# A change to a kernel

A Trainium2 kernel in raw Bass. Each change is traced through the code before it is run; then its result is given, and at the end why.

## The inputs

From the reference program:

~~~python
kernel_name = 'mk_conv_attn_hybrid_d4_conv_nchw256_r2_570b21'
~~~

The reference program's inputs, by name, type and shape:

~~~text
x: float32 [4, 128, 32, 32]
L0_conv_Wq: float32 [128, 128]
L0_conv_Wk: float32 [128, 128]
L0_conv_Wv: float32 [128, 128]
L0_conv_bq: float32 [128]
L0_conv_bk: float32 [128]
L0_conv_bv: float32 [128]
L1_conv_dw_w: float32 [3, 128, 1, 3, 3]
L1_conv_dw_b: float32 [3, 128]
L1_conv_pw_w: float32 [3, 384, 128]
L1_conv_pw_b: float32 [3, 384]
L1_conv_pos_w: float32 [3, 128, 1, 3, 3]
L1_conv_pos_b: float32 [3, 128]
L1_conv_fusion_w: float32 [128, 384]
L1_conv_fusion_b: float32 [128]
L2_attn_WQ: float32 [128, 128]
L2_attn_WK: float32 [128, 128]
L2_attn_WV: float32 [128, 128]
L2_ffn_gate_w: float32 [128, 16]
L2_ffn_gate_b: float32 [16]
L2_ffn_w1: float32 [16, 128, 256]
L2_ffn_w2: float32 [16, 128, 256]
L2_ffn_w3: float32 [16, 256, 128]
L3_attn_edge_index: int32 [2, 32768]
L3_attn_edge_attr: float32 [32768, 3]
L3_attn_Wq: float32 [128, 128]
L3_attn_bq: float32 [128]
L3_attn_Wk: float32 [128, 128]
L3_attn_bk: float32 [128]
L3_attn_Wv: float32 [128, 128]
L3_attn_bv: float32 [128]
L3_attn_Wo: float32 [128, 128]
L3_attn_bo: float32 [128]
L3_attn_We: float32 [3, 8]
L3_attn_be: float32 [8]
L3_ffn_router_w: float32 [8, 128]
L3_ffn_w1: float32 [8, 128, 128]
L3_ffn_b1: float32 [8, 128]
L3_ffn_w2: float32 [8, 128, 128]
L3_ffn_b2: float32 [8, 128]
~~~

## The kernel

This version passes the check below. Parts that the changes do not touch are left out, as marked.

~~~python
import struct
from contextlib import ExitStack
import concourse.bass as bass
from concourse import mybir
F32 = mybir.dt.float32
BF16 = mybir.dt.bfloat16
U16 = mybir.dt.uint16
U32 = mybir.dt.uint32
I32 = mybir.dt.int32
ALU = mybir.AluOpType
ACT = mybir.ActivationFunctionType
AX = mybir.AxisListType
P = 128
B, C, H, W = 4, 128, 32, 32
N = H * W
TILES = B * N // P
HEADS, HD = 8, 16
# ... lines 18 to 31 left out
        for sem in self.sems:
# ... lines 33 to 35 left out
class Chain:
    def __init__(self, eng, sem, base=0):
        self.eng, self.sem, self.base, self.n = eng, sem, base, 0
    def __call__(self, ins):
        self.n += 1
        ins.then_inc(self.sem, 1)
        self.eng.wait_ge(self.sem, self.base + self.n)
def hold(eng, sem, value, held):
    eng.wait_ge(sem, value)
    eng.sem_inc(held, 1)
def flat(ap):
    return ap.rearrange("p a b -> p (a b)")
def at(t, i):
    if len(t.shape) == 3:
        return t[:, bass.ds(i, 1), :].rearrange("p o n -> p (o n)")
    return t[:, bass.ds(i, 1), :, :].rearrange("p o a n -> p (o a) n")
class Machine:
    def __init__(self, nc, ctx, ins):
        self.nc, self.ctx, self.ins = nc, ctx, ins
        self.xc = self.sb("x_channels", [P, B, N], F32)
        self.tt = self.xc[:].rearrange("p b (t c) -> p (b t) c", c=C)
        self.xnT = self.sb("normalised_channels", [P, B, N], F32)
        self.ident = self.sb("ident", [P, P], F32)
        self.identb = self.sb("identb", [P, P], BF16)
# ... lines 60 to 65 stand in the diff
    def psum(self, name, shape, ctx):
        return ctx.enter_context(self.nc.psum_tensor(f"{name}_bank", shape, F32))
    def sem(self, name, ctx):
        return ctx.semaphore(name)
def make_identities(m):
    nc = m.nc
    with Stage(nc) as ctx:
        zeroed, made, loaded = (m.sem(f"i_{x}", ctx) for x in ("zeroed", "made", "loaded"))
        block = ctx.enter_context(nc.Block())
        @block.sync
        def _(sp):
            sp.dma_start(m.xc[:], m.ins["x"].rearrange("b c h w -> c b (h w)")).then_inc(loaded, 16)
            sp.wait_ge(loaded, 16)
        @block.gpsimd
        def _(pool):
            pool.memset(m.ident[:], 0.0).then_inc(zeroed, 1)
            pool.memset(m.identb[:], 0.0).then_inc(zeroed, 1)
            pool.wait_ge(zeroed, 2)
            for one in (m.ident, m.identb):
                pool.affine_select(out=one[:], in_=one[:], compare_op=ALU.not_equal, fill=1.0, base=0,
                                   pattern=[[-1, P]], channel_multiplier=1).then_inc(made, 1)
            pool.wait_ge(made, 2)
def group_norm(m, name, out_of, eps=1e-5):
    nc = m.nc
    with Stage(nc) as ctx:
        sb = lambda n, s, dt=F32: m.sb(f"{name}_{n}", s, dt, ctx)
        group, stats, mv, moments = sb("group", [P, P]), sb("stats", [P, B * 2, 6]), sb("mv", [P, B, 2]), sb("moments", [P, 2, B])
        gm, rstd, tmp, epsb = sb("gm", [P, 2, B]), sb("rstd", [P, B]), sb("tmp", [P, B]), sb("eps", [P, 1])
        ps = m.psum(f"{name}_ps", [P, 2 * B], ctx)
        loaded, ready, summed, rooted, dve_step = (m.sem(f"{name}_{x}", ctx) for x in ("loaded", "ready", "summed", "rooted", "dve"))
        block = ctx.enter_context(nc.Block())
        @block.sync
        def _(sp):
            sp.dma_start(group[:], m.ins["c_group"]).then_inc(loaded, 16)
        @block.tensor
        def _(pe):
            pe.wait_ge(loaded, 16)
            pe.wait_ge(ready, 1)
            pe.matmul(ps[:], group[:], flat(moments[:]), start=True, stop=True).then_inc(summed, 1)
        @block.scalar
        def _(act):
            act.wait_ge(ready, 2)
            act.activation(tmp[:], rstd[:], ACT.Sqrt, bias=epsb[:]).then_inc(rooted, 1)
        @block.vector
        def _(dve):
# ... lines 111 to 121 left out
            dve.tensor_tensor(moments[:, 1, :], mv[:, :, 1], tmp[:], ALU.add).then_inc(ready, 1)
# ... lines 123 to 125 left out
            dve.tensor_tensor(rstd[:], gm[:, 1, :], tmp[:], ALU.subtract).then_inc(ready, 1)
            dve.wait_ge(rooted, 1)
            step(dve.reciprocal(rstd[:], tmp[:]))
            for b in range(B):
                src, dst = out_of(b)
                last = dve.tensor_scalar(dst, src, gm[:, 0, b:b + 1], rstd[:, b:b + 1], ALU.subtract, ALU.mult)
            step(last)
def token_norm(m, name, keep=None, collected=None, eps=1e-5):
    nc = m.nc
    G = 4
# ... lines 136 to 170 stand in the diff
                        add_experts(g)
                    tiles = range(g * G, (g + 1) * G)
                    for t in tiles:
                        dve.bn_stats(stats[:, t, :], m.tt[:, t, :]).then_inc(spread, 1)
                    dve.wait_ge(spread, G * (g + 1))
                    for t in tiles:
                        last = dve.bn_aggr(mv[:, t, :], stats[:, t, :])
                    last.then_inc(ready, 1)
                if g >= 1:
                    before = slice((g - 1) * G, g * G)
                    dve.wait_ge(rooted, g)
                    dve.wait_ge(ready, g)
                    step(dve.reciprocal(rstd[:, before], root[:, before]))
                    for t in range(before.start, before.stop):
                        dve.tensor_scalar(xn[:, t, :], m.tt[:, t, :], mv[:, t, 0:1], rstd[:, t:t + 1], ALU.subtract, ALU.mult).then_inc(normed, 1)
        @block.scalar
        def _(act):
            for g in range(GROUPS + 1):
                if g < GROUPS:
                    act.wait_ge(ready, g + 1)
                    act.activation(root[:, g * G:(g + 1) * G], mv[:, g * G:(g + 1) * G, 1], ACT.Sqrt, bias=epsb[:]).then_inc(rooted, 1)
                if g >= 1:
                    act.wait_ge(turned, g)
                    act.activation(m.xnT[:].rearrange("p b n -> p (b n)")[:, (g - 1) * G * P:g * G * P], ps[(g - 1) % 2][:], ACT.Copy).then_inc(taken, 1)
            act.wait_ge(taken, GROUPS)
        @block.tensor
        def _(pe):
            for g in range(GROUPS):
                if g >= 2:
                    pe.wait_ge(taken, g - 1)
                pe.wait_ge(normed, G * (g + 1))
                for t in range(G):
                    last = pe.transpose(ps[g % 2][:, t * P:(t + 1) * P], xn[:, g * G + t, :], m.ident[:])
                last.then_inc(turned, 1)
def one_head_attention(m, name, wq, wk, wv, bq, bk, bv, scale, causal, routed=None):
    nc = m.nc
    T = N // P
    with Stage(nc) as ctx:
        sb = lambda n, s, dt=F32: m.sb(f"{name}_{n}", s, dt, ctx)
        w = sb("w", [P, 3, C])
        bqk, bvb = sb("bqk", [P, 2]), sb("bvb", [P, C])
        xs, q, k, v = sb("xs", [P, N]), sb("q", [P, N]), sb("k", [P, N]), sb("v", [P, T, C])
        neg, rows, inv = sb("neg", [P, T]), sb("rows", [P, T]), sb("inv", [P, T])
# ... lines 214 to 218 left out
        o_ps = m.psum(f"{name}_o", [P, 512], ctx)
        r_ps = m.psum(f"{name}_r", [P, 512], ctx)
# ... lines 221 to 227 stand in the diff
        @block.sync
        def _(sp):
            for i, x in enumerate((wq, wk, wv)):
                sp.dma_start(w[:, i, :], x).then_inc(S["loaded"], 16)
            if not causal:
                sp.dma_start(bqk[:, 0:1], bq.rearrange("(c o) -> c o", o=1)).then_inc(S["loaded"], 16)
                sp.dma_start(bqk[:, 1:2], bk.rearrange("(c o) -> c o", o=1)).then_inc(S["loaded"], 16)
                sp.dma_start(bvb[:], bv.rearrange("(o c) -> o c", o=1).broadcast_to((P, C))).then_inc(S["loaded"], 16)
            else:
                sp.dma_start(tril[:], m.ins["c_tril"]).then_inc(S["loaded"], 16)
            sp.wait_ge(S["loaded"], 16 * (4 if causal else 6))
            if routed:
                clear_routed(sp, None, routed, zeros, zeroed, cleared)
        @block.gpsimd
        def _(pool):
            if routed:
                clear_routed(None, pool, routed, zeros, zeroed, cleared)
            pool.tensor_copy(xs[:], m.xnT[:, 0, :]).then_inc(S["staged"], 1)
            with pool.Fori(0, B - 1) as b:
                hold(pool, S["v_made"], b + 1, S["held"])
                pool.tensor_copy(xs[:], at(m.xnT, b + 1)).then_inc(S["staged"], 1)
# ... lines 249 to 368 left out
                dve.tensor_tensor(tile, r_ps[:, 0:P], tile, ALU.add).then_inc(S["added"], 1)
# ... lines 370 to 425 left out
def turn_activations(m, name, out=None):
    nc = m.nc
    G = 4
    with Stage(nc) as ctx:
        ps = [m.psum(f"{name}_ps{i}", [P, G * P], ctx) for i in range(4)]
        turned, taken, stored = (m.sem(f"{name}_{x}", ctx) for x in ("turned", "taken", "stored"))
        block = ctx.enter_context(nc.Block())
        flat_x = m.xc[:].rearrange("p b n -> p (b n)")
        GROUPS = TILES // G
        @block.tensor
        def _(pe):
            for g in range(GROUPS):
                if g >= 4:
                    pe.wait_ge(taken, g - 3)
                for t in range(G):
                    last = pe.transpose(ps[g % 4][:, t * P:(t + 1) * P], m.tt[:, g * G + t, :], m.ident[:])
                last.then_inc(turned, 1)
        @block.vector
        def _(dve):
            for g in range(GROUPS):
                dve.wait_ge(turned, g + 1)
                dve.tensor_copy(flat_x[:, g * G * P:(g + 1) * G * P], ps[g % 4][:]).then_inc(taken, 1)
        if out is not None:
            @block.sync
            def _(sp):
                for b in range(B):
                    sp.wait_ge(taken, (b + 1) * GROUPS // B)
                    sp.dma_start(out[b].rearrange("c h w -> c (h w)"), m.xc[:, b, :]).then_inc(stored, 16)
                sp.wait_ge(stored, B * 16)
class HeadScratch:
    def __init__(self, nc, name, n):
        self.together = n <= 256
        shape = [3, P, B, n] if self.together else [B, 3, P, n]
        self.q, self.k = (nc.dram_tensor(f"{name}_{x}_parts", shape, BF16, kind="Internal").ap() for x in "qk")
        self.v = nc.dram_tensor(f"{name}_v", [B, min(P, n), n // min(P, n), HEADS * SLOT], F32, kind="Internal").ap()
# ... lines 461 to 467 left out
def many_heads_attention(m, name, n, scratch, out, scale, bias_parts=None, ahead=None):
# ... lines 469 to 473 left out
    whole = scratch.together
# ... lines 475 to 478 left out
    R, SLOTS = UC // T, CPB * T
# ... lines 480 to 485 left out
    with Stage(nc) as ctx:
        sb = lambda nm, s, dt=F32: m.sb(f"{name}_{nm}", s, dt, ctx)
# ... lines 488 to 496 left out
            sums_dram = nc.dram_tensor(f"{name}_sums_d", [4, n], F32, kind="Internal").ap()
            inverse_dram = nc.dram_tensor(f"{name}_inverse_d", [4, n], F32, kind="Internal").ap()
# ... lines 499 to 501 left out
        cleared, biased = m.sem(f"{name}_cleared", ctx), m.sem(f"{name}_biased", ctx)
# ... lines 503 to 506 left out
        scored, exped, mixed, kept, dve_step = (m.sem(f"{name}_{x}", ctx) for x in ("scored", "exped", "mixed", "kept", "dve"))
# ... lines 508 to 510 left out
        zeroed, ahead_loaded = m.sem(f"{name}_zeroed", ctx), m.sem(f"{name}_ahead_loaded", ctx)
        if not whole:
            m.rounds += 2 * B - 1
        block = ctx.enter_context(nc.Block())
# ... lines 515 to 544 left out
        def _(sp):
            def load_qk(b, s, loaded):
                for parts, dram, slots in ((qs, scratch.q, Q_PART), (ks, scratch.k, K_PART)):
                    for slot, level in enumerate(slots):
                        rows = slice(slot * HD, (slot + 1) * HD)
# ... lines 550 to 565 left out
            def rows(b, c):
# ... lines 567 to 705 left out
        def _(act):
            def emit(b, slots):
                for k in range(slots):
                    of, place = behind(b, k, LAG)
                    if of is None:
                        continue
                    group = of * SLOTS + place
                    if not isinstance(group, int) or group >= 2:
                        act.wait_ge(mixed, group - 1)
                    for j in range(4):
                        act.wait_ge(scored, 4 * group + j + 1)
                        to = prob[(4 * (group if whole else place) + j) % 8]
                        act.activation(to[:], t_ps[score_bank(of, place, j)[0]][0:TN, 0:CH], ACT.Exp, scale=scale).then_inc(exped, 1)
            over_batches(act, emit)
# ... lines 720 to 796 left out
        self.loaded = m.sem(f"scale{i}_loaded", ctx)
# ... lines 798 to 805 left out
def conv_head_inputs(m, name, sizes, scratch, padded, taps, ins):
    nc = m.nc
    ROUNDS = [(0, b) for b in range(B)] + [(1, None), (2, None)]
    R = len(ROUNDS)
    FULL = N
    with Stage(nc) as ctx:
        sb = lambda nm, s, dt=F32: m.sb(f"{name}_{nm}", s, dt, ctx)
        weights = [ScaleWeights(m, ctx, i, ins) for i in range(3)]
# ... lines 814 to 825 left out
        block = ctx.enter_context(nc.Block())
# ... lines 827 to 844 left out
        def image(t, r):
            i = ROUNDS[r][0]
            rows = sizes[i] if i == 0 else B * (sizes[i] + 2) - 2
# ... lines 848 to 873 left out
        def _(pool):
            for p in range(2):
                pool.memset(v[:, p, :].rearrange("p (t d) -> p t d", d=SLOT)[:, :, HD:SLOT], 1.0).then_inc(ones, 1)
# ... lines 877 to 952 left out
        def _(dve):
# ... lines 954 to 985 left out
            def pool_by_two(i):
                step = Chain(dve, pool_step, 2 * i)
                size, half, fine, coarse = sizes[i], sizes[i] // 2, padded[i], padded[i + 1]
# ... lines 989 to 1028 left out
        sb = lambda nm, s, dt=F32: m.sb(f"{name}_{nm}", s, dt, ctx)
# ... lines 1030 to 1035 left out
        ones, loaded, staged, qk_made, v_made, qk_kept, taken, cast, left, split, stored = (
            m.sem(f"{name}_{z}", ctx) for z in ("ones", "loaded", "staged", "qk_made", "v_made", "qk_kept", "taken", "cast", "left", "split", "stored"))
        block = ctx.enter_context(nc.Block())
# ... lines 1039 to 1062 left out
        def _(pool):
            for p in range(2):
                pool.memset(v[:, p, :].rearrange("p (t d) -> p t d", d=SLOT)[:, :, HD:SLOT], 1.0).then_inc(ones, 1)
# ... lines 1066 to 1082 left out
        def _(pe):
            pe.wait_ge(loaded, 96)
            with pe.Fori(0, B) as b:
                pe.wait_ge(staged, b + 1)
                pe.wait_ge(qk_kept, 2 * b + 2)
                for i in range(2):
                    for c in range(NC):
                        pe.matmul(qk_ps[i][:, c * CH:(c + 1) * CH], wqk[:, i, :], src[:, c * CH:(c + 1) * CH], start=True, stop=True).then_inc(qk_made, 1)
                pe.wait_ge(taken, b + 1)
                for t in range(T):
                    last = pe.matmul(v_ps[:, t * C:(t + 1) * C], src[:, t * P:(t + 1) * P], wvs[:], start=True, stop=True)
                last.then_inc(v_made, 1)
# ... lines 1095 to 1119 left out
        self.weight = m.sb(f"{name}_weight", [P, TILES, 2], F32, ctx)
        self.slots = [m.sb(f"{name}_slots{i}", [P, TILES], U32, ctx) for i in range(2)]
def route(m, name, n_experts, gate, gate_bias, picks, combine=None, combineT=None):
    nc = m.nc
    E = n_experts
    with Stage(nc) as ctx:
        sb = lambda nm, s, dt=F32: m.sb(f"{name}_{nm}", s, dt, ctx)
        gw, gb, logits, iota = sb("gw", [P, E]), sb("gb", [P, E]), sb("logits", [P, TILES, E]), sb("iota", [P, E])
        top, index, indexf = sb("top", [P, TILES, 8]), sb("index", [P, TILES, 8], U32), sb("indexf", [P, TILES, 2])
        gap, odds, weight = sb("gap", [P, TILES]), sb("odds", [P, TILES]), picks.weight
        ps = m.psum(f"{name}_ps", [P, TILES, E], ctx)
        dT_ps = [m.psum(f"{name}_d{i}", [P, 512], ctx) for i in range(2)] if combineT is not None else None
        loaded, made, counted, compared, exped, combined, turned, taken, dve_step = (
            m.sem(f"{name}_{x}", ctx) for x in ("loaded", "made", "counted", "compared", "exped", "combined", "turned", "taken", "dve"))
        block = ctx.enter_context(nc.Block())
        n_loads = 2 if gate_bias is not None else 1
        @block.sync
        def _(sp):
            sp.dma_start(gw[:], gate).then_inc(loaded, 16)
            if gate_bias is not None:
                sp.dma_start(gb[:], gate_bias.rearrange("(o e) -> o e", o=1).broadcast_to((P, E))).then_inc(loaded, 16)
        @block.gpsimd
        def _(pool):
            pool.iota(iota[:], pattern=[[1, E]], base=0, channel_multiplier=0, allow_small_or_imprecise_dtypes=True).then_inc(counted, 1)
        @block.tensor
        def _(pe):
            pe.wait_ge(loaded, 16 * n_loads)
            for t in range(TILES):
                last = pe.matmul(ps[:, t, :], m.xnT[:].rearrange("p b n -> p (b n)")[:, t * P:(t + 1) * P], gw[:], start=True, stop=True)
            last.then_inc(made, 1)
            if combineT is not None:
                pe.wait_ge(combined, 1)
                for g in range(TILES // 4):
                    if g >= 2:
                        pe.wait_ge(taken, g - 1)
                    for t in range(4):
                        last = pe.transpose(dT_ps[g % 2][0:E, t * P:(t + 1) * P], combine[:, 4 * g + t, :], m.ident[:])
                    last.then_inc(turned, 1)
        @block.scalar
        def _(act):
            act.wait_ge(compared, 1)
            act.activation(odds[:], gap[:], ACT.Exp).then_inc(exped, 1)
        @block.vector
        def _(dve):
# ... lines 1164 to 1181 left out
            dve.wait_ge(counted, 1)
            numbers = iota[:].rearrange("p (o e) -> p o e", o=1).broadcast_to((P, TILES, E))
            for i, to in enumerate(picks.one_hot):
                step(dve.tensor_tensor(to[:], numbers, indexf[:, :, i:i + 1].broadcast_to((P, TILES, E)), ALU.is_equal))
            if combine is not None:
                for i, to in enumerate(picks.one_hot):
                    step(dve.tensor_tensor(to[:], to[:], weight[:, :, i:i + 1].broadcast_to((P, TILES, E)), ALU.mult))
                dve.tensor_tensor(combine[:], picks.one_hot[0][:], picks.one_hot[1][:], ALU.add).then_inc(combined, 1)
            if combineT is not None:
                for g in range(TILES // 4):
                    dve.wait_ge(turned, g + 1)
                    dve.tensor_copy(combineT[:, g, :], dT_ps[g % 2][0:E, :]).then_inc(taken, 1)
# ... lines 1194 to 1211 stand in the diff
def edge_bias(m, name, ctx, targets, attributes, we, be, bias_parts):
    nc = m.nc
    EDGES = targets.shape[0]
    CHUNK, KEYS = 8192, N // P
    CHUNKS = EDGES // CHUNK
    sb = lambda nm, s, dt=F32: m.sb(f"{name}_{nm}", s, dt, ctx)
    raw, a, c_, short = sb("raw", [P, EDGES // P], I32), sb("a", [P, EDGES // P]), sb("c", [P, EDGES // P]), sb("short", [P, EDGES // P], U16)
    text = [sb(f"text{i}", [P, CHUNK + KEYS], U16) for i in range(2)]
    keys, where = sb("keys", [P, KEYS], I32), sb("where", [P, CHUNKS, KEYS], U32)
    place, miss, best, found, index = sb("place", [P, CHUNKS, KEYS]), sb("miss", [P, CHUNKS, KEYS]), sb("best", [P, KEYS]), sb("found", [P, KEYS]), sb("index", [P, KEYS], U32)
    rows, rowsT, wb = sb("rows", [P, KEYS, 4]), sb("rowsT", [4, N]), sb("wb", [4, HEADS])
    bias, rest, parts = sb("bias", [HEADS, N]), sb("rest", [HEADS, N]), sb("parts", [HEADS, 3, N], BF16)
    ps, b_ps = m.psum(f"{name}_ps", [P, N], ctx), m.psum(f"{name}_b", [P, N], ctx)
    dram = nc.dram_tensor(f"{name}_targets", [EDGES], U16, kind="Internal").ap()
    loaded, packed, sent, keyed, keys_set, chunk_in, searched, indexed, ones, masked, turned, kept, summed, split, stored, dve_step = (
        m.sem(f"{name}_{x}", ctx) for x in ("loaded", "packed", "sent", "keyed", "keys_set", "chunk_in", "searched", "indexed",
                                            "ones", "masked", "turned", "kept_", "summed", "split", "stored", "dve"))
    def sync(sp):
# ... lines 1230 to 1235 left out
        for i in range(CHUNKS):
            if i >= 2:
                sp.wait_ge(searched, i - 1)
            sp.dma_start(text[i % 2][:, 0:CHUNK], dram[i * CHUNK:(i + 1) * CHUNK].rearrange("(o e) -> o e", o=1).broadcast_to((P, CHUNK))).then_inc(chunk_in, 16)
# ... lines 1240 to 1246 left out
    def gpsimd(pool):
        pool.wait_ge(indexed, 1)
        for r in range(KEYS):
            pool.indirect_dma_start(out=rows[:, r, 0:3], out_offset=None, in_=attributes,
                                    in_offset=bass.IndirectOffsetOnAxis(ap=index[:, r:r + 1], axis=0)).then_inc(m.gathered, 16)
        pool.wait_ge(m.gathered, 16 * KEYS)
    def vector(dve):
# ... lines 1254 to 1281 left out
        dve.tensor_tensor(rows[:], rows[:], found[:].rearrange("p (k o) -> p k o", o=1).broadcast_to((P, KEYS, 4)), ALU.mult).then_inc(masked, 1)
        dve.wait_ge(turned, 1)
        dve.tensor_copy(rowsT[:], ps[0:4, :]).then_inc(kept, 1)
# ... lines 1285 to 1287 left out
    def tensor(pe):
# ... lines 1289 to 1291 left out
        last.then_inc(turned, 1)
        pe.wait_ge(kept, 1)
# ... lines 1294 to 1297 left out
class ExpertWeights:
# ... lines 1299 to 1302 left out
    def load(self, sp, loaded):
        w1, w2, w3 = self.dram
# ... lines 1305 to 1311 stand in the diff
        beside_sync, beside_prepare, beside_gpsimd, beside_vector, beside_tensor = beside(ctx)
        weights_loaded = m.sem(f"{name}_weights_loaded", ctx)
        sb = lambda nm, s, dt=F32: m.sb(f"{name}_{nm}", s, dt, ctx)
        before, ones = sb("before", [P, P]), sb("ones", [P, P])
        both, total, scan = sb("both", [P, TILES, E]), sb("total", [P, TILES, E]), [sb(f"scan{i}", [P, TILES, E]) for i in range(2)]
        count, tiles_i, tiles, ends = sb("count", [P, E]), sb("tiles_i", [P, E], I32), sb("tiles", [P, E]), [sb(f"ends{i}", [P, E]) for i in range(2)]
# ... lines 1318 to 1324 stand in the diff
            sp.dma_start(before[:], m.ins["c_before"]).then_inc(loaded, 16)
            beside_sync(sp)
            sp.wait_ge(weights_loaded, 48)
# ... lines 1328 to 1333 stand in the diff
            pe.wait_ge(ready, 2)
            pe.matmul(within_ps[:].rearrange("p t e -> p (t e)"), before[:], both[:].rearrange("p t e -> p (t e)"), start=True, stop=True)
            pe.matmul(total_ps[:].rearrange("p t e -> p (t e)"), ones[:], both[:].rearrange("p t e -> p (t e)"), start=True, stop=True).then_inc(counted, 1)
            beside_tensor(pe)
# ... lines 1338 to 1351 stand in the diff
            step = Chain(dve, dve_step)
            dve.tensor_tensor(both[:], picks.one_hot[0][:], picks.one_hot[1][:], ALU.add).then_inc(ready, 1)
            dve.memset(ones[:], 1.0).then_inc(ready, 1)
            dve.wait_ge(counted, 1)
# ... lines 1356 to 1364 left out
            base, slot = scan[now], scan[1 - now]
# ... lines 1366 to 1381 left out
            for i in range(2):
                step(dve.tensor_tensor(both[:], slot[:], picks.one_hot[i][:], ALU.mult))
                step(dve.tensor_reduce(slotf[:, i, :], both[:], AX.X, ALU.add))
                dve.tensor_copy(picks.slots[i][:], slotf[:, i, :]).then_inc(placed, 1)
            dve.wait_ge(numbered, 1)
            step(dve.tensor_tensor(past[:], end[0:1, :].rearrange("p (o e) -> p o e", o=1).broadcast_to((1, ROUTED_TILES, E)),
                                   numbers[:].rearrange("p (t o) -> p t o", o=1).broadcast_to((1, ROUTED_TILES, E)), ALU.is_le))
            step(dve.tensor_reduce(expert[:], past[:], AX.X, ALU.add))
            step(dve.tensor_scalar(expert[:], expert[:], float(E - 1), None, ALU.min))
            step(dve.tensor_copy(routed.tile_expert[:], expert[:]))
            beside_vector(dve)
def routed_experts(m, name, n_experts, weights, routed):
    nc = m.nc
    E, hidden, HC, ST, CHUNK = n_experts, weights.hidden, weights.chunks, STEP_TILES, 5
    w12, w3s = weights.w12, weights.w3
# ... lines 1397 to 1436 stand in the diff
                    pe.wait_ge(made, i * ST + j + 1)
                    pe.matmul(h_ps[j % 2][:], xT[j % 2][:], w12[:, bass.ds(expert, 1), :].rearrange("p o h -> p (o h)"), start=True, stop=True).then_inc(opened, 1)
                    return expert
                def turn_hidden(j):
                    pe.wait_ge(made, i * ST + j + 3)
                    pe.wait_ge(kept, i * ST + j + 1)
                    for k in range(HC):
                        last = pe.transpose(t_ps[j % 2][:, k * P:(k + 1) * P], hid[j % 2][:, k * P:(k + 1) * P], m.ident[:])
                    last.then_inc(turned, 1)
                def closing(j, expert):
                    pe.wait_ge(kept, i * ST + j + 3)
                    pe.wait_ge(y_kept, i * ST + j + 1)
                    for k in range(HC):
                        last = pe.matmul(y_ps[j % 2][:, 0:C], hidT[j % 2][:, k, :], w3s[:, bass.ds(expert, 1), k, :].rearrange("p o c -> p (o c)"), start=(k == 0), stop=(k == HC - 1))
                    last.then_inc(mixed, 1)
                experts = {}
                for slot in range(ST + 3):
                    if slot < ST:
                        turn_x(slot)
                    if 0 <= slot - 1 < ST:
                        experts[slot - 1] = opening(slot - 1)
                    if 0 <= slot - 2 < ST:
                        turn_hidden(slot - 2)
                    if 0 <= slot - 3 < ST:
                        closing(slot - 3, experts.pop(slot - 3))
# ... lines 1462 to 1468 stand in the diff
                    act.activation(xT[j % 2][:], x_ps[j % 2][:, 0:P], ACT.Copy).then_inc(x_kept, 1)
                def open_gate(j):
                    act.wait_ge(opened, i * ST + j + 3)
                    act.wait_ge(made, i * ST + j + 1)
                    act.activation(gate[j % 2][:], h_ps[j % 2][:, 0:hidden], ACT.Silu).then_inc(gated, 1)
                for slot in range(ST + 1):
                    if slot < ST:
# ... lines 1476 to 1478 left out
        @block.vector
        def _(dve):
# ... lines 1481 to 1489 stand in the diff
                    dve.tensor_tensor(hid[j % 2][:], gate[j % 2][:], h_ps[j % 2][:, hidden:2 * hidden], ALU.mult).then_inc(made, 1)
                def keep_hidden(j):
                    dve.wait_ge(turned, i * ST + j + 3)
                    dve.wait_ge(mixed, i * ST + j + 1)
# ... lines 1494 to 1502 stand in the diff
                    if 0 <= slot - 1 < ST:
                        keep_hidden(slot - 1)
                    if 0 <= slot - 2 < ST:
                        keep_y(slot - 2)
def gelu_experts(m, name, n_experts, w1, b1, w2, b2, combine, combineT, xn):
    nc = m.nc
    E, TG = n_experts, 4
    GROUPS = TILES // TG
    with Stage(nc) as ctx:
        sb = lambda nm, s, dt=F32: m.sb(f"{name}_{nm}", s, dt, ctx)
# ... lines 1513 to 1517 left out
        loaded, staged, opened, made, mixed, biased, bias_added, added = (
            m.sem(f"{name}_{x}", ctx) for x in ("loaded", "staged", "opened", "made", "mixed", "biased", "bias_added", "added"))
        block = ctx.enter_context(nc.Block())
        @block.sync
        def _(sp):
            sp.dma_start(w1s[:], w1.rearrange("e c h -> c e h")).then_inc(loaded, 16)
            sp.dma_start(w2s[:], w2.rearrange("e h c -> h e c")).then_inc(loaded, 16)
            sp.dma_start(b1s[:], b1).then_inc(loaded, 16)
            sp.dma_start(b2s[:], b2).then_inc(loaded, 16)
# ... lines 1527 to 1550 left out
        def _(act):
            act.wait_ge(loaded, 64)
            with act.Fori(0, GROUPS) as g:
                for e in range(E):
                    act.wait_ge(opened, g * E + e + 1)
                    if e >= 2:
                        act.wait_ge(mixed, g * E + e - 1)
                    act.activation(hid[e % 2][:], h_ps[e % 2][:], ACT.Gelu, bias=b1s[:, e:e + 1]).then_inc(made, 1)
        @block.vector
        def _(dve):
# ... lines 1561 to 1564 left out
            def add_group(g, further):
                group = m.tt[:, bass.ds(g * TG, TG), :]
# ... lines 1567 to 1573 left out
                for e in range(E):
                    dve.wait_ge(mixed, g * E + e + 1)
                    dve.wait_ge(added, 2 + g * E + e)
                    for t in range(TG):
                        tile = m.tt[:, bass.ds(g * TG + t, 1), :].rearrange("p o c -> p (o c)")
                        weight = combine[:, bass.ds(g * TG + t, 1), e:e + 1].rearrange("p o e -> p (o e)")
# ... lines 1580 to 1590 left out
        for to, _ in self.padded:
            pool.memset(to[:], 0.0).then_inc(zeroed, 1)
    def load(self, sp, zeroed, loaded):
        for to, dram in self.plain:
            sp.dma_start(to, dram).then_inc(loaded, 16)
        sp.wait_ge(zeroed, len(self.padded))
        for to, rows in self.padded:
# ... lines 1598 to 1602 left out
def output_projection(m, name, heads_out, wp, bob):
    nc = m.nc
    T = N // P
    with Stage(nc) as ctx:
        sb = lambda nm, s, dt=F32: m.sb(f"{name}_{nm}", s, dt, ctx)
        src, total = [sb(f"src{i}", [P, 2, N]) for i in range(2)], [sb(f"total{i}", [P, T, C]) for i in range(2)]
        ps = [m.psum(f"{name}_ps{i}", [P, T, C], ctx) for i in range(2)]
        staged, made, taken, added = (m.sem(f"{name}_{x}", ctx) for x in ("staged", "made", "taken", "added"))
        block = ctx.enter_context(nc.Block())
        @block.scalar
        def _(act):
            act.sem_inc(made, 2)
            with act.Fori(0, B // 2) as i:
                for p in range(2):
                    b = 2 * i + p
                    act.wait_ge(made, b + 1)
                    act.activation(src[p][:], heads_out[:, :, bass.ds(b, 1), :].rearrange("p h o n -> p (h o) n"), ACT.Copy).then_inc(staged, 1)
        @block.tensor
        def _(pe):
            with pe.Fori(0, B // 2) as i:
                for p in range(2):
                    b = 2 * i + p
                    pe.wait_ge(staged, b + 1)
                    pe.wait_ge(taken, b + 1)
                    for t in range(T):
                        for half in range(2):
                            last = pe.matmul(ps[p][:, t, :], src[p][:, half, t * P:(t + 1) * P], wp[:, half, :], start=(half == 0), stop=(half == 1))
                    last.then_inc(made, 1)
        @block.vector
        def _(dve):
            dve.sem_inc(taken, 2)
            dve.sem_inc(added, 2)
            with dve.Fori(0, B // 2) as i:
                for p in range(2):
                    b = 2 * i + p
                    dve.wait_ge(made, b + 3)
                    dve.wait_ge(added, b + 1)
                    dve.tensor_tensor(total[p][:], ps[p][:], bob[:].rearrange("p (o c) -> p o c", o=1).broadcast_to((P, T, C)), ALU.add).then_inc(taken, 1)
                    dve.wait_ge(taken, b + 3)
                    tokens = at(m.xc, b)
                    dve.tensor_tensor(tokens, tokens, total[p][:].rearrange("p t c -> p (t c)"), ALU.add).then_inc(added, 1)
def fuse_scales(m, name, outs, wp, up2, up4, fb):
    nc = m.nc
    with Stage(nc) as ctx:
        sb = lambda nm, s, dt=F32: m.sb(f"{name}_{nm}", s, dt, ctx)
        s2, s4, f = sb("s2", [P, 2, 256]), sb("s4", [P, 2, 64]), sb("f", [P, 3, C])
        f_ps, ps = m.psum(f"{name}_f", [P, 4, C], ctx), m.psum(f"{name}_ps", [P, N], ctx)
        staged, projected, kept, fused, added = (m.sem(f"{name}_{x}", ctx) for x in ("staged", "projected", "kept_", "fused", "added"))
        block = ctx.enter_context(nc.Block())
# ... lines 1652 to 1703 left out
                def _(sp):
                    for i in range(3):
                        for j, kind in enumerate(("dw", "pos")):
                            sp.dma_start(taps[i][:, j, 0:9], ins[f"L1_conv_{kind}_w"][i].rearrange("c o y x -> c (o y x)")).then_inc(tap_loaded, 16)
                            sp.dma_start(taps[i][:, j, 9:10], ins[f"L1_conv_{kind}_b"][i].rearrange("(c o) -> c o", o=1)).then_inc(tap_loaded, 16)
                    sp.wait_ge(tap_loaded, 12 * 16)
                @block.gpsimd
                def _(pool):
                    for one in padded:
                        pool.memset(one[:], 0.0).then_inc(bordered, 1)
                    pool.wait_ge(bordered, 3)
# ... lines 1715 to 1728 left out
def hybrid_kernel(nc, ins, out):
    with ExitStack() as ctx:
# ... lines 1731 to 1736 left out
        token_norm(m, "ln2")
        with ExitStack() as layer:
            routed = Routed(m, layer)
            one_head_attention(m, "attn2", ins["L2_attn_WQ"], ins["L2_attn_WK"], ins["L2_attn_WV"], None, None, None, C ** -0.5, True, routed)
            picks = Picks(m, layer, "pick", 16)
            weights = ExpertWeights(m, layer, 16, 2 * C, ins["L2_ffn_w1"], ins["L2_ffn_w2"], ins["L2_ffn_w3"])
# ... lines 1743 to 1754 stand in the diff
            head_inputs(m, "in3", scratch, *(ins[f"L3_attn_{x}"] for x in ("Wq", "Wk", "Wv", "bq", "bk", "bv")), k_scale=HD ** -0.5)
            wo, bo = m.sb("wo", [P, 2, C], F32, layer), m.sb("bo", [P, C], F32, layer)
            ahead = Ahead([(bo[:], ins["L3_attn_bo"].rearrange("(o c) -> o c", o=1).broadcast_to((P, C)))], [(wo, ins["L3_attn_Wo"])])
            many_heads_attention(m, "heads3", N, scratch, heads_out, 1.0, bias_parts, ahead)
            output_projection(m, "project", heads_out, wo, bo)
# ... lines 1760 to 1766 stand in the diff
def spreading_matrix(factor):
    import numpy as np
    def line(fine):
        at_ = (np.arange(fine) + 0.5) / factor - 0.5
        weight = np.maximum(0.0, 1.0 - np.abs(at_[None, :] - np.arange(fine // factor)[:, None]))
        return weight / weight.sum(0, keepdims=True)
    return np.kron(line(H), line(W)).astype(np.float32)
def kernel(**inputs):
# ... lines 1775 to 1789 left out
    for name in arrays:
        arrays[name] = np.ascontiguousarray(arrays[name])
        ins[name] = nc.dram_tensor(name, arrays[name].shape, mybir.dt.from_np(arrays[name].dtype), kind="ExternalInput").ap()
# ... lines 1793 to 1795 left out
~~~

## The check

Each version is built for the chip and then run in the instruction-level simulator with its race detector on. The run must end, and the outputs must be finite and agree with the reference within bounds. A version can fail by a data race, a semaphore race, a deadlock, NaN or inf, wrong values, a read of memory that it has not written, or a refusal by the build. The simulator fills memory that was never written with NaN and refuses most reads of bytes that still belong to an earlier tile. The race detector takes semaphore waits and drains, with what follows from them, as order. Queue order serves between TensorE's matmuls and transposes, except in the row-tile case below; on another engine it does not order a compute instruction's write after an earlier compute instruction's read, whatever the distance. It also counts as data races, when nothing orders them, two engines on one PSUM bank and 32-partition quadrant, reads included; two matmuls from different row tiles of one tiling mode into one bank and quadrant; and two Pool instructions in which different Q7 cores both read or both write the same 16 partitions, the cores being counted from each operand's start partition. A wait on an engine's compute instruction covers its earlier compute instructions. Most reads of SBUF or PSUM bytes last written under another tensor's name are refused, padding included.

## Change 1, to the kernel above

~~~diff
--- before.py
+++ after.py
@@ -60,6 +60,7 @@
         self.sums_out, self.sums_in, self.inverse_out, self.inverse_in, self.gathered = (
             nc.alloc_semaphore(x) for x in ("sums_out", "sums_in", "inverse_out", "inverse_in", "gathered"))
         self.rounds = 0
+        self.y_out = [nc.alloc_semaphore(f"y_out{i}") for i in range(STEP_TILES // 5)]
         self.scattered, self.fetched = nc.alloc_semaphore("scattered"), [nc.alloc_semaphore(f"fetched{i}") for i in range(8)]
     def sb(self, name, shape, dt, ctx=None):
         return (ctx or self.ctx).enter_context(self.nc.sbuf_tensor(name, shape, dt))
@@ -136,35 +137,32 @@
     GROUPS = TILES // G
     with Stage(nc) as ctx:
         sb = lambda n, s, dt=F32: m.sb(f"{name}_{n}", s, dt, ctx)
-        xn = keep if keep is not None else sb("xn", [P, TILES, C])
+        xn = keep if keep is not None else sb("xn", [P, TILES, C])[:]
         stats, mv = sb("stats", [P, TILES, 6]), sb("mv", [P, TILES, 2])
         root, rstd, epsb = sb("root", [P, TILES]), sb("rstd", [P, TILES]), sb("eps", [P, 1])
-        got = sb("got", [P, TILES, 2, C]) if collected is not None else None
+        got = [sb(f"got{i}", [P, TILES, C]) for i in range(2)] if collected is not None else None
         ps = [m.psum(f"{name}_ps{i}", [P, G * P], ctx) for i in range(2)]
         added, spread, ready, rooted, normed, turned, taken, dve_step = (
             m.sem(f"{name}_{x}", ctx) for x in ("added", "spread", "ready", "rooted", "normed", "turned", "taken", "dve"))
         block = ctx.enter_context(nc.Block())
-        @block.gpsimd
-        def _(pool):
+        @block.sync
+        def _(sp):
             if collected is not None:
-                picks, routed = collected
-                for t in range(TILES):
-                    for i, slots in enumerate(picks.slots):
-                        pool.indirect_dma_start(out=got[:, t, i, :], out_offset=None, in_=routed.y,
-                                                in_offset=bass.IndirectOffsetOnAxis(ap=slots[:, t:t + 1], axis=0)).then_inc(m.fetched[t // G], 16)
+                for g in range(GROUPS):
+                    for i in range(2):
+                        rows = collected.y[i * TILES * P:(i + 1) * TILES * P, :].rearrange("(p t) c -> p t c", t=TILES)
+                        sp.dma_start(got[i][:, g * G:(g + 1) * G, :], rows[:, g * G:(g + 1) * G, :]).then_inc(m.fetched[g], 16)
         @block.vector
         def _(dve):
             step = Chain(dve, dve_step)
             step(dve.memset(epsb[:], eps))
             def add_experts(g):
-                dve.wait_ge(m.fetched[g], 2 * G * 16)
-                for i in range(2):
-                    if i == 1:
-                        dve.wait_ge(added, (2 * g + 1) * G)
-                    for t in range(g * G, (g + 1) * G):
-                        dve.scalar_tensor_tensor(out=m.tt[:, t, :], in0=got[:, t, i, :], scalar=collected[0].weight[:, t, i:i + 1], in1=m.tt[:, t, :],
-                                                 op0=ALU.mult, op1=ALU.add).then_inc(added, 1)
-                dve.wait_ge(added, (2 * g + 2) * G)
+                dve.wait_ge(m.fetched[g], 2 * 16)
+                group = slice(g * G, (g + 1) * G)
+                dve.tensor_tensor(got[0][:, group, :], got[0][:, group, :], got[1][:, group, :], ALU.add).then_inc(added, 1)
+                dve.wait_ge(added, 2 * g + 1)
+                dve.tensor_tensor(m.tt[:, group, :], m.tt[:, group, :], got[0][:, group, :], ALU.add).then_inc(added, 1)
+                dve.wait_ge(added, 2 * g + 2)
             for g in range(GROUPS + 1):
                 if g < GROUPS:
                     if collected is not None:
@@ -221,7 +219,7 @@
         names = ("loaded", "staged", "qk_made", "v_made", "qk_kept", "v_kept", "scored", "maxed", "exped", "masked", "turned", "turn_kept",
                  "mixed", "inverted", "scaled", "out_turned", "added", "dve", "held")
         S = {x: m.sem(f"{name}_{x}", ctx) for x in names}
-        zeros = sb("zeros", [P, STEP_TILES * C]) if routed else None
+        zeros = sb("zeros", [P, STEP_TILES, ROW]) if routed else None
         zeroed, cleared = m.sem(f"{name}_zeroed", ctx), m.sem(f"{name}_cleared", ctx)
         block = ctx.enter_context(nc.Block())
         width = lambda t: (t + 1) * P if causal else N
@@ -1194,18 +1192,22 @@
                 dve.wait_ge(taken, TILES // 4)
 ROUTED_TILES = 2 * TILES + 16
 STEP_TILES = 40
+ROW = C + 2
+SPARE = 2 * TILES * P
 class Routed:
     def __init__(self, m, ctx):
         rows = (ROUTED_TILES + STEP_TILES) * P
-        self.x = m.nc.dram_tensor("routed_x", [rows, C], F32, kind="Internal").ap()
-        self.y = m.nc.dram_tensor("routed_y", [ROUTED_TILES * P, C], F32, kind="Internal").ap()
+        self.x = m.nc.dram_tensor("routed_x", [rows, ROW], F32, kind="Internal").ap()
+        self.y = m.nc.dram_tensor("expert_y", [SPARE + P, C], F32, kind="Internal").ap()
         self.tile_expert = m.sb("tile_expert", [1, ROUTED_TILES], I32, ctx)
 def clear_routed(sp, pool, routed, zeros, zeroed, cleared):
     if pool is not None:
         pool.memset(zeros[:], 0.0).then_inc(zeroed, 1)
+        pool.wait_ge(zeroed, 1)
+        pool.iota(zeros[:, :, C:C + 1], pattern=[[0, STEP_TILES]], base=SPARE, channel_multiplier=1, allow_small_or_imprecise_dtypes=True).then_inc(zeroed, 1)
     if sp is not None:
-        sp.wait_ge(zeroed, 1)
-        rows = routed.x.rearrange("(k p r) c -> k p (r c)", p=P, r=STEP_TILES)
+        sp.wait_ge(zeroed, 2)
+        rows = routed.x.rearrange("(k r p) c -> k p r c", p=P, r=STEP_TILES)
         for k in range(rows.shape[0]):
             sp.dma_start(rows[k], zeros[:]).then_inc(cleared, 16)
         sp.wait_ge(cleared, 16 * rows.shape[0])
@@ -1305,7 +1307,7 @@
         sp.dma_start(self.w12[:, :, 0:self.hidden], w1.rearrange("e c h -> c e h")).then_inc(loaded, 16)
         sp.dma_start(self.w12[:, :, self.hidden:], w2.rearrange("e c h -> c e h")).then_inc(loaded, 16)
         sp.dma_start(self.w3[:], w3.rearrange("e (k h) c -> h e k c", k=self.chunks)).then_inc(loaded, 16)
-def dispatch_tokens(m, name, picks, routed, xn, weights, beside):
+def dispatch_tokens(m, name, picks, routed, rows, weights, beside):
     nc = m.nc
     E = picks.one_hot[0].shape[2]
     with Stage(nc) as ctx:
@@ -1318,7 +1320,8 @@
         slotf = sb("slotf", [P, 2, TILES])
         numbers, past, expert = sb("numbers", [1, ROUTED_TILES]), sb("past", [1, ROUTED_TILES, E]), sb("expert", [1, ROUTED_TILES])
         within_ps, total_ps = m.psum(f"{name}_within", [P, TILES, E], ctx), m.psum(f"{name}_total", [P, TILES, E], ctx)
-        loaded, ready, counted, numbered, placed, dve_step = (m.sem(f"{name}_{x}", ctx) for x in ("loaded", "ready", "counted", "numbered", "placed", "dve"))
+        loaded, ready, counted, numbered, placed, doubled, aimed, dve_step = (
+            m.sem(f"{name}_{x}", ctx) for x in ("loaded", "ready", "counted", "numbered", "placed", "doubled", "aimed", "dve"))
         block = ctx.enter_context(nc.Block())
         @block.sync
         def _(sp):
@@ -1328,6 +1331,11 @@
         @block.scalar
         def _(act):
             weights.load(act, weights_loaded)
+            for h in range(2):
+                half = slice(h * TILES // 2, (h + 1) * TILES // 2)
+                act.activation(rows[:, half, 1, 0:C], rows[:, half, 0, 0:C], ACT.Copy).then_inc(doubled, 1)
+            for i in range(2):
+                act.activation(rows[:, :, i, C + 1], picks.weight[:, :, i], ACT.Copy).then_inc(doubled, 1)
         @block.tensor
         def _(pe):
             pe.wait_ge(loaded, 16)
@@ -1338,14 +1346,18 @@
         @block.gpsimd
         def _(pool):
             pool.iota(numbers[:], pattern=[[1, ROUTED_TILES]], base=0, channel_multiplier=0, allow_small_or_imprecise_dtypes=True).then_inc(numbered, 1)
+            for i in range(2):
+                pool.iota(rows[:, :, i, C:C + 1], pattern=[[1, TILES]], base=i * TILES * P, channel_multiplier=TILES, allow_small_or_imprecise_dtypes=True).then_inc(aimed, 1)
             beside_prepare(pool)
+            pool.wait_ge(aimed, 2)
+            pool.wait_ge(doubled, 4)
             pool.wait_ge(placed, 2)
             for t in range(TILES):
                 if t == 3 * TILES // 4:
                     beside_gpsimd(pool)
-                for slots in picks.slots:
+                for i, slots in enumerate(picks.slots):
                     pool.indirect_dma_start(out=routed.x, out_offset=bass.IndirectOffsetOnAxis(ap=slots[:, t:t + 1], axis=0),
-                                            in_=xn[:, t, :], in_offset=None).then_inc(m.scattered, 16)
+                                            in_=rows[:, t, i, :], in_offset=None).then_inc(m.scattered, 16)
             pool.wait_ge(m.scattered, 16 * 2 * TILES)
         @block.vector
         def _(dve):
@@ -1397,40 +1409,45 @@
     CHUNKS, STEPS = ST // CHUNK, ROUTED_TILES // ST
     with Stage(nc) as ctx:
         sb = lambda nm, s, dt=F32: m.sb(f"{name}_{nm}", s, dt, ctx)
-        xs, ys = sb("xs", [P, ST, C]), sb("ys", [P, ST, C])
+        xs, ys, aims = sb("xs", [P, ST, ROW]), sb("ys", [P, ST, C]), sb("aims", [P, ST], U32)
         pairs = lambda nm, s: [sb(f"{nm}{i}", s) for i in range(2)]
         xT, gate, hid, hidT = pairs("xT", [P, P]), pairs("gate", [P, hidden]), pairs("hid", [P, hidden]), pairs("hidT", [P, HC, P])
         x_ps, h_ps, t_ps, y_ps = ([m.psum(f"{name}_{x}{i}", [P, 512], ctx) for i in range(2)] for x in ("xp", "hp", "tp", "yp"))
-        x_in, y_out = [m.sem(f"{name}_x_in{q}", ctx) for q in range(CHUNKS)], [m.sem(f"{name}_y_out{q}", ctx) for q in range(CHUNKS)]
-        x_turned, x_kept, opened, gated, made, turned, kept, mixed, y_kept = (
-            m.sem(f"{name}_{x}", ctx) for x in ("x_turned", "x_kept", "opened", "gated", "made", "turned", "kept_", "mixed", "y_kept"))
+        x_in, y_out = [m.sem(f"{name}_x_in{q}", ctx) for q in range(CHUNKS)], m.y_out
+        x_turned, x_kept, opened, gated, made, turned, kept, mixed, y_kept, aimed = (
+            m.sem(f"{name}_{x}", ctx) for x in ("x_turned", "x_kept", "opened", "gated", "made", "turned", "kept_", "mixed", "y_kept", "aimed"))
         block = ctx.enter_context(nc.Block())
         x_tiles = routed.x.rearrange("(t p) c -> p t c", p=P)
-        y_tiles = routed.y.rearrange("(t p) c -> p t c", p=P)
         @block.sync
         def _(sp):
             for q in range(CHUNKS):
                 sp.dma_start(xs[:, q * CHUNK:(q + 1) * CHUNK, :], x_tiles[:, q * CHUNK:(q + 1) * CHUNK, :]).then_inc(x_in[q], 16)
-            with sp.Fori(0, STEPS) as i:
+            for i in range(STEPS):
                 for q in range(CHUNKS):
-                    sp.wait_ge(x_turned, i * ST + (q + 1) * CHUNK)
+                    sp.wait_ge(y_kept, 2 + i * ST + (q + 1) * CHUNK)
                     sp.dma_start(xs[:, q * CHUNK:(q + 1) * CHUNK, :], x_tiles[:, bass.ds((i + 1) * ST + q * CHUNK, CHUNK), :]).then_inc(x_in[q], 16)
-                    sp.wait_ge(y_kept, 2 + i * ST + (q + 1) * CHUNK)
-                    sp.dma_start(y_tiles[:, bass.ds(i * ST + q * CHUNK, CHUNK), :], ys[:, q * CHUNK:(q + 1) * CHUNK, :]).then_inc(y_out[q], 16)
             for q in range(CHUNKS):
-                sp.wait_ge(y_out[q], 16 * (STEPS + 1))
                 sp.wait_ge(x_in[q], 16 * (STEPS + 1))
+        @block.gpsimd
+        def _(pool):
+            for i in range(STEPS):
+                for j in range(ST):
+                    pool.wait_ge(y_kept, 3 + i * ST + j)
+                    pool.indirect_dma_start(out=routed.y, out_offset=bass.IndirectOffsetOnAxis(ap=aims[:, j:j + 1], axis=0),
+                                            in_=ys[:, j, :], in_offset=None).then_inc(y_out[j // CHUNK], 16)
+            for q in range(CHUNKS):
+                pool.wait_ge(y_out[q], 16 * CHUNK * STEPS)
         @block.tensor
         def _(pe):
             pe.sem_inc(opened, 2)
             pe.sem_inc(turned, 2)
             pe.sem_inc(mixed, 2)
-            with pe.Fori(0, STEPS) as i:
+            for i in range(STEPS):
                 def turn_x(j):
                     if j % CHUNK == 0:
                         pe.wait_ge(x_in[j // CHUNK], 16 * i + 16)
                     pe.wait_ge(x_kept, i * ST + j + 1)
-                    pe.transpose(x_ps[j % 2][:, 0:P], xs[:, j, :], m.ident[:]).then_inc(x_turned, 1)
+                    pe.transpose(x_ps[j % 2][:, 0:P], xs[:, j, 0:C], m.ident[:]).then_inc(x_turned, 1)
                 def opening(j):
                     expert = pe.value_load(routed.tile_expert[0:1, bass.ds(i * ST + j, 1)], min_val=0, max_val=E - 1)
                     pe.wait_ge(x_kept, i * ST + j + 3)
@@ -1462,7 +1479,7 @@
         @block.scalar
         def _(act):
             act.sem_inc(x_kept, 2)
-            with act.Fori(0, STEPS) as i:
+            for i in range(STEPS):
                 def keep_x(j):
                     act.wait_ge(x_turned, i * ST + j + 1)
                     act.wait_ge(opened, i * ST + j + 1)
@@ -1481,9 +1498,7 @@
             dve.sem_inc(made, 2)
             dve.sem_inc(kept, 2)
             dve.sem_inc(y_kept, 2)
-            for q in range(CHUNKS):
-                dve.sem_inc(y_out[q], 16)
-            with dve.Fori(0, STEPS) as i:
+            for i in range(STEPS):
                 def make(j):
                     dve.wait_ge(gated, i * ST + j + 1)
                     dve.wait_ge(turned, i * ST + j + 1)
@@ -1494,9 +1509,14 @@
                     dve.tensor_copy(hidT[j % 2][:].rearrange("p k t -> p (k t)"), t_ps[j % 2][:, 0:HC * P]).then_inc(kept, 1)
                 def keep_y(j):
                     if j % CHUNK == 0:
-                        dve.wait_ge(y_out[j // CHUNK], 16 * i + 16)
+                        q = j // CHUNK
+                        dve.wait_ge(x_in[q], 16 * i + 16)
+                        if i >= 1:
+                            dve.wait_ge(y_out[q], 16 * CHUNK * i)
+                        dve.tensor_copy(aims[:, j:j + CHUNK], xs[:, j:j + CHUNK, C]).then_inc(aimed, 1)
+                        dve.wait_ge(aimed, CHUNKS * i + q + 1)
                     dve.wait_ge(mixed, i * ST + j + 3)
-                    dve.tensor_copy(ys[:, j, :], y_ps[j % 2][:, 0:C]).then_inc(y_kept, 1)
+                    dve.tensor_scalar(ys[:, j, :], y_ps[j % 2][:, 0:C], xs[:, j, C + 1:C + 2], None, ALU.mult).then_inc(y_kept, 1)
                 for slot in range(ST + 2):
                     if slot < ST:
                         make(slot)
@@ -1743,12 +1763,12 @@
             bias_parts = nc.dram_tensor("bias_parts", [3, HEADS, N], BF16, kind="Internal").ap()
             beside = lambda ctx: edge_bias(m, "edges", ctx, ins["targets"], ins["attributes"], ins["L3_attn_We"], ins["L3_attn_be"], bias_parts)
             with ExitStack() as inputs:
-                xn = m.sb("xn3", [P, TILES, C], F32, inputs)
-                token_norm(m, "ln3", keep=xn)
+                rows = m.sb("rows3", [P, TILES, 2, ROW], F32, inputs)
+                token_norm(m, "ln3", keep=rows[:, :, 0, 0:C])
                 route(m, "route2", 16, ins["L2_ffn_gate_w"], ins["L2_ffn_gate_b"], picks)
-                dispatch_tokens(m, "dispatch", picks, routed, xn, weights, beside)
+                dispatch_tokens(m, "dispatch", picks, routed, rows, weights, beside)
             routed_experts(m, "experts2", 16, weights, routed)
-            token_norm(m, "ln4", collected=(picks, routed))
+            token_norm(m, "ln4", collected=routed)
         with ExitStack() as layer:
             heads_out = m.sb("heads_out", [P, 2, B, N], F32, layer)
             scratch = HeadScratch(nc, "edge", N)
@@ -1760,7 +1780,7 @@
         with ExitStack() as layer:
             combine, combineT = m.sb("combine3", [P, TILES, 8], F32, layer), m.sb("combineT3", [8, TILES // 4, 512], F32, layer)
             xn = m.sb("xn5", [P, TILES, C], F32, layer)
-            token_norm(m, "ln5", keep=xn)
+            token_norm(m, "ln5", keep=xn[:])
             route(m, "route3", 8, ins["L3_ffn_router_w"], None, Picks(m, layer, "pick3", 8), combine, combineT)
             gelu_experts(m, "experts3", 8, ins["L3_ffn_w1"], ins["L3_ffn_b1"], ins["L3_ffn_w2"], ins["L3_ffn_b2"], combine, combineT, xn)
         turn_activations(m, "to_channels", out)
~~~

### Trace

1. The hunks in order.
- `Machine` gains `y_out`, 40 // 5 = 8 semaphores.
- `token_norm`: `got` becomes two [P, 32, 128] tiles, loaded from `collected.y` by sync on `fetched[g]`. `add_experts` becomes two adds.
- `zeros` becomes [P, 40, 130].
- `Routed`: `ROW` = 130, `SPARE` = 8192, `x` is [15360, 130], `y` is [8320, 128]. `clear_routed` gains an iota and a new row layout.
- `dispatch_tokens`: scalar doubles the token rows and writes weights to column 129. Pool writes targets to column 128. The scatter sends 130 columns.
- `routed_experts`: python loops, `aims`, y scattered by Pool, the refill gated by `y_kept`, and `keep_y` scaling by the weight.
- The caller has `rows3` [P, 32, 2, 130] and keep views.

2. Clearing. The Pool memset raises `zeroed` to 1, `pool.wait_ge(zeroed, 1)` passes, and the iota raises it to 2. Sync waits for 2. The iota value is 8192 + p in every r. With `"(k r p) c -> k p r c"`, k = 3, row (40k + r)·128 + p gets target 8192 + p, zero data and weight 0. The load uses `"(t p) c -> p t c"`, so a padding entry on partition p aims at 8192 + p. Every `routed.x` row is written. Each engine has 8 partitions × 40 runs of 520 bytes, far below the 65,535 descriptors the Trainium skill gives as the limit in its DMA page. This closes.

3. Are the dispatch rows complete before the scatter? Slot 0, columns 0:128, comes from `token_norm` through `keep`. Slot 1 comes from two ScalarE copies, and column 129 from two more, so `doubled` = 4. Column 128 comes from two iotas, so `aimed` = 2. All these byte sets are disjoint. Pool waits for 2, 4 and `placed` 2. `weight` and slot 0 were written in earlier stages. Closed by `pool.wait_ge(doubled, 4)`.

4. Do the targets match the final read? The iota gives i·4096 + 32p + t. The reader takes `collected.y[i*4096:(i+1)*4096]` as `"(p t) c"`, so (p, t) reads row i·4096 + 32p + t. For p = 127, t = 31, i = 1 this is 8191, just below `SPARE`. All values are exact in fp32. Each row 0..8191 has one writer, and weight times output is applied before the scatter. The sums agree.

5. Space in dispatch. The printed or inferable parts are `xc` and `xnT` 32768, expert weights about 49152, picks about 4.9 KB, `rows3` 33280, dispatch tiles about 16 KB, `text` 32800, and `bias`, `rest`, `parts`, `rowsT` 18432. That is near 190 KB plus terms in EDGES. The usable size is about 208 KiB, so no overflow is shown. `rows3` is 16896 bytes larger than `xn3`.

6. `xs` refill. Sync at i = 0, q = 0 waits `y_kept` ≥ 7, meaning tiles 0..4 are kept. `keep_y(4)` waited `mixed` ≥ 7, that is PE's closing of tile 4, which follows `turn_x(4)` on PE. The two VectorE readers of `xs` come no later than `y_kept`. At i = 0, q = 7 it waits for 42. At i = 1, q = 7 it waits for 82 and loads tiles 115..119, which exist. `x_in[q]` ends at 48, as awaited. A second increment of `x_in[q]` cannot come before either reader's wait for 16, because it needs the chunk's `y_kept`. Closed.

7. `aims` and `ys` reuse. The DVE copy raises `aimed`, and `wait_ge(aimed, 8i + q + 1)` follows. Pool waits `3 + i*ST + j`; at i = 0, j = 0 this is 3, so tile 0 is kept and its aims are complete. At i = 1, chunk 0, DVE waits `y_out[0]` ≥ 80, which is all five step-0 scatters, before overwriting `aims` or `ys`. No step-1 scatter can fill that count, since it needs a later `y_kept`. The last count is 160. No circular wait appears: Pool needs only `y_kept`, and DVE needs only scatters of kept tiles.

8. Operand legality in `keep_y`. The input is PSUM fp32, the scalar is a [P, 1] SBUF fp32 value and the output is SBUF, so there is one tensor input from PSUM. The aims copy turns fp32 into u32 with 5 strided elements. Both are legal. `pe.value_load` is now traced 80 times where the loop body traced 40. How its registers are freed is not printed, so this stays an open build risk only.

9. Are writes into `routed.y` from different scatters disjoint? Real entries are, by step 4. Padding entries are not: every padding entry on partition p, whatever its tile, carries 8192 + p. There are 80 tiles of 128 = 10240 entries, and 8192 are real, so exactly 2048 are padding over 128 spare rows. That is an average of 16 writers per spare row. Within one DMA the 128 spare rows are distinct, since p differs, so the duplicate-index rule inside one DMA is kept.

10. What orders two such DMAs? Pool has `pool.wait_ge(y_kept, 3 + i * ST + j)` and then the next `indirect_dma_start`. `y_kept` tells that DVE filled `ys`, not that the previous scatter landed. With at most one partly filled tile for each of 16 experts, 2048 padding entries cannot all sit in partial tiles (at most 16·127 = 2032), so at least one tile is wholly padding. It writes all 128 spare rows, as padding in another tile also does at some rows. The `y_out` wait at i = 1 orders step 0's chunk q before step 1's chunk q, but nothing orders neighbours inside a chunk. If tiles 78 and 79 both hold padding, both scatters write 8192 + p with only `y_kept` ≥ 81 and 82 between them. The Trainium skill's DMA page says two DMAs through the same engine or queue are not ordered in completion, and that the completion semaphore orders them. This is an unordered write-write pair in DRAM, though both write zeros.

11. Does the passing code contain such a pair? Its 64 scatters into `routed.x` also go out with no wait on `m.scattered` between them, but their slots are unique, so no bytes meet. That shows the detector does not treat the whole `out` tensor as written; it does not show that repeated rows are excused. A detector using real addresses meets the overlap, while one skipping indirect targets would not.

12. Remaining places. `fetched[g]` receives two DMAs, 32, as awaited. `added` runs 2g + 1 and 2g + 2, with a wait between the dependent adds. The `[:]` views keep AP indexing valid. `y` is complete before ln4 through Pool's wait for 160.

13. Weighing. Values, counts and reuse all close. The one fault found is the shared spare rows of step 9, written by several scatters in flight, with no wait on `y_out` between them. Next is the unseen register use of step 8. The data race on `expert_y` rows 8192..8319 is the forecast, with real doubt whether indirect targets are compared row by row.

Verdict before the run: it fails with a data race (chance of passing: 45 in 100).

### Result

The version failed with a data race.

~~~text
RaceCondition: Single-core race (core 0)
WRITE(expert_y) without proper synchronization with prior op WRITE(expert_y) that updates y_out0 to 48, but this WRITE only waited on y_out0 >= 0. Both are SDMA packets (numbered per (queue, engine) ring, over the whole run, in the order their producers registered them): prior is packet #102 on SWDGE queue 0 (qPoolDynamic) engine 0; current is packet #107 on SWDGE queue 0 (qPoolDynamic) engine 0: same ring (engine 0), but no packet from #102 up to (not including) #107 carries DMB or WB, and a bit on the later packet itself orders nothing before it. Remedy: DMB or WB on the earlier packet (or o [cut]
Prior Instruction I-9500 :  PL DMACopy out=[dt.float32@expert_y_set:[[128, 8320], [1, 128]]] in=[dt.float32@experts2_ys_set+256:[[5120, 128], [1, 128]], dt.uint32@experts2_aims_set+2:[[40, 128], [1, 1]], R[Pool_last_index_9498]] queue=qPoolDynamic mode=Copy oob_is_err=True cce_op=AluOpType.bypass single_packet=False ant_dge_precooked=False  update:S[y_out0]+=16
Current Instruction I-9520 :  PL DMACopy out=[dt.float32@expert_y_set:[[128, 8320], [1, 128]]] in=[dt.float32@experts2_ys_set+896:[[5120, 128], [1, 128]], dt.uint32@experts2_aims_set+7:[[40, 128], [1, 1]], R[Pool_last_index_9518]] queue=qPoolDynamic mode=Copy oob_is_err=True cce_op=AluOpType.bypass single_packet=False ant_dge_precooked=False  update:S[y_out1]+=16
~~~

## Trying a fix

Steps 9 and 10 found this fault. I-9500 (`aims` +2, `y_out0` to 48) and I-9520 (`aims` +7, `y_out1`) are step 0's tiles 2 and 7, whose padding shares `expert_y` rows 8192 + p. The remedy text is cut. Each in-flight tile needs its own spare rows.

~~~diff
--- before.py
+++ after.py
@@ -1199,5 +1199,5 @@
         rows = (ROUTED_TILES + STEP_TILES) * P
         self.x = m.nc.dram_tensor("routed_x", [rows, ROW], F32, kind="Internal").ap()
-        self.y = m.nc.dram_tensor("expert_y", [SPARE + P, C], F32, kind="Internal").ap()
+        self.y = m.nc.dram_tensor("expert_y", [SPARE + STEP_TILES * P, C], F32, kind="Internal").ap()
         self.tile_expert = m.sb("tile_expert", [1, ROUTED_TILES], I32, ctx)
 def clear_routed(sp, pool, routed, zeros, zeroed, cleared):
@@ -1205,5 +1205,5 @@
         pool.memset(zeros[:], 0.0).then_inc(zeroed, 1)
         pool.wait_ge(zeroed, 1)
-        pool.iota(zeros[:, :, C:C + 1], pattern=[[0, STEP_TILES]], base=SPARE, channel_multiplier=1, allow_small_or_imprecise_dtypes=True).then_inc(zeroed, 1)
+        pool.iota(zeros[:, :, C:C + 1], pattern=[[P, STEP_TILES]], base=SPARE, channel_multiplier=1, allow_small_or_imprecise_dtypes=True).then_inc(zeroed, 1)
     if sp is not None:
         sp.wait_ge(zeroed, 2)
~~~

Padding in tile r of a step now aims at 8192 + 128r + p, at most 13311, inside 13312 rows and exact in fp32. The 40 tiles of one step no longer meet. Step 1 reuses step 0's rows only after DVE's wait for `y_out[q]` 80, passed to Pool through `y_kept`. SBUF tiles and counts are unchanged; only DRAM grows. The main risk is a hidden fault in the rest of `routed_experts` or in ln4. Chance of passing: 84 in 100.

The patched version passed the check.

The run confirms the cause: with spare rows of their own for the 40 tiles of a step, no race is left; the patched version was not run on a chip. It cures the fault and adds no wait. Step 1 reuses the spare rows behind the existing `y_out[q]` wait. The scatters and their overlap with one another stay, and only the targets that the clearing writes change; the price is 5120 spare DRAM rows in place of 128. No other place shows the same slip.

## Why change 1 failed

The deciding rule is in the Trainium skill's DMA page: neither a shared ring nor a shared queue orders the write of one DMA after the write of an earlier one; a wait for the earlier one's full completion count does. Before the change, plain DMAs stored y in slot order, each chunk to rows of its own, so no two stores met.

On a chip the unordered writes are real. By the code, however, both carry zeros (zero rows, weight 0) into rows ≥ 8192, while ln4 reads only 0..8191, so no result would change (not run).

The trace in hindsight. The forecast was right, and by the real cause; steps 9 and 10 decided it and hold. Step 10 looked at neighbours inside a chunk, with tiles 78 and 79 as the example. The reported pair crosses chunks, and the same missing wait covers it. The results settle step 11's doubt: the checker does flag indirect scatters into `expert_y`, while the patched version, whose tiles in flight name distinct rows, is accepted. They also settle the build risk of step 8 and the space question of step 5, which rested on unprinted lines, since the program was built and ran. Neither was a fault, and the patched version keeps that code.

To carry over. When a scatter gains dummy rows for padding, check whether two DMAs in flight can name the same dummy row. Even if the row is never read, give the DMAs in flight together distinct dummy rows or make the later DMA wait on the earlier one's completion count.
